# A change to a kernel

A Trainium2 kernel in raw Bass. Each change is traced through the code before it is run; then its result is given, and at the end why.

## The inputs

The reference program's inputs, by name, type and shape:

~~~text
x: float32 [8, 512, 256]
ctx_1024: float32 [8, 1024, 256]
mask_BxSxS2_bk1: bool [8, 512, 1024]
L0_xattn_Wq: float32 [256, 256]
L0_xattn_bq: float32 [256]
L0_xattn_Wk: float32 [256, 256]
L0_xattn_bk: float32 [256]
L0_xattn_Wv: float32 [256, 256]
L0_xattn_bv: float32 [256]
L0_xattn_Wo: float32 [256, 256]
L0_xattn_bo: float32 [256]
L0_ffn_Ws1: float32 [256, 1024]
L0_ffn_bs1: float32 [1024]
L0_ffn_Ws2: float32 [512, 256]
L0_ffn_bs2: float32 [256]
L0_ffn_We1: float32 [12, 256, 1536]
L0_ffn_be1: float32 [12, 1536]
L0_ffn_We2: float32 [12, 768, 256]
L0_ffn_be2: float32 [12, 256]
L0_ffn_Wr: float32 [256, 12]
L0_ffn_br: float32 [12]
~~~

## The kernel

This version passes the check below. Parts that the changes do not touch are left out, as marked.

~~~python
import concourse.bass as bass
from concourse import mybir
from contextlib import ExitStack
FP32, FP16, BF16 = mybir.dt.float32, mybir.dt.float16, mybir.dt.bfloat16
I32, U32, U8 = mybir.dt.int32, mybir.dt.uint32, mybir.dt.uint8
ALU, ACT, AX = mybir.AluOpType, mybir.ActivationFunctionType, mybir.AxisListType
P = 128
B, TQ, TK, D = 8, 512, 1024, 256
H, DH = 16, 16
QT = TQ // P
DT = D // P
N = B * TQ
# ... lines 13 to 17 left out
E, HS, HR = 12, 512, 768
# ... lines 19 to 23 left out
class Path:
    ONCE = ("cleared", "extras")
    ONLY_MASKED = ("mask_loaded", "mask_ready", "negm")
    def __init__(self, nc, ctx, name, chunks, buffers, masked, before=None):
# ... lines 28 to 30 left out
        self.per = dict(
            x_loaded=16, ctx_loaded=16 * c, res_loaded=16, mask_loaded=16, mask_ready=1,
            ln1_link=2, ve1=1, rstd1=1, xn_ready=1, xT_mm=2, xTh=2, xTl=2, q_mm=2, qf=2, qh=2, ql=2,
            cT_mm=c, cTh=c, cTl=c, k_mm=c, kf=c, kh=c, kl=c, v_mm=c, v_ready=c,
            qstk_w=32, qs_loaded=128, kstk_w=32 * c, kz_loaded=(96 if masked else 128) * c,
            s_mm=32 * c, max_done=32 * c, negm=1, mT_mm=1, mT_ready=1, m_saved=16, m_rows=32,
            st_mm=32 * c, exp_done=32 * c, pv_mm=8 * c, oT_ready=4, oX_mm=4, rec=4, on_ready=4,
            onT_mm=2, onTh=2, onTl=2, o_mm=2, res_ready=1, x1_done=2, ln2_link=2, ve2=1, rstd2=1,
            xn2_ready=1, xn2_saved=16, acc_done=1, x2T_mm=2, x2h=2, x2l=2, r_mm=1, rt_link=5,
            cleared=1, extras=16 * 2 * (buffers + max(buffers, c)))
        if before is None:
            self.passed = ctx.enter_context(nc.semaphore(f"{name}_passed"))
            self.sem = {n: ctx.enter_context(nc.semaphore(f"{name}_{n}")) for n in self.per}
            self.ahead = dict(self.per)
        else:
            self.passed, self.sem = before.passed, before.sem
            self.ahead = {n: before.ahead[n] + before.per[n] * (0 if n in self.ONLY_MASKED else 1 if n in self.ONCE else B)
                          for n in self.per}
    def start_ahead(self, eng):
        for n, s in self.sem.items():
            eng.sem_inc(s, self.ahead[n])
    def until(self, eng, name, count, alone=False):
        if isinstance(count, int) and count <= 0:
            return
        eng.wait_ge(self.sem[name], count + self.ahead[name])
        if alone and not isinstance(count, int):
# ... lines 57 to 64 stand in the diff
    sem, until, of, sem_per = path.sem, path.until, path.of, path.per
    def sb(name, shape, dt):
        return ctx.enter_context(nc.sbuf_tensor(f"{path.name}_{name}", shape, dt))
    xbuf = sb("xbuf", [P, QT, D], FP32)
    xres = sb("xres", [P, QT, D], FP32)
    xn = sb("xn", [P, QT, D], FP32)
    stats = sb("stats", [P, QT, 6], FP32)
    mv = sb("mv", [P, QT, 2], FP32)
    rstd = sb("rstd", [P, QT], FP32)
    xTh = sb("xTh", [P, DT, TQ], FP16)
# ... lines 75 to 87 left out
    V = [sb(f"V{u}", [P, 2, H, 32], FP32) for u in range(nk)]
# ... lines 89 to 106 left out
    x2l = sb("x2l", [P, DT, TQ], FP16)
# ... lines 108 to 110 left out
    topf = sb("topf", [P, QT, 2], FP32)
    if general:
        mask8 = sb("mask8", [P, QT, TK], U8)
        maskb = sb("maskb", [P, QT, TK], BF16)
    psS = [ctx.enter_context(nc.psum_tensor(f"{path.name}_psS{i}", [P, 512], FP32)) for i in range(2)]
    psT = [ctx.enter_context(nc.psum_tensor(f"{path.name}_psT{i}", [P, 512], FP32)) for i in range(2)]
    psV = [ctx.enter_context(nc.psum_tensor(f"{path.name}_psV{i}", [P, 512], FP32)) for i in range(2)]
    psM = [ctx.enter_context(nc.psum_tensor(f"{path.name}_psM{i}", [P, 512], FP32)) for i in range(2)]
    qstk, kstk = scratch["qstk"], scratch["kstk"]
    x_v = io["x"].rearrange("b (t p) d -> b p t d", p=P)
# ... lines 121 to 126 stand in the diff
        if general:
# ... lines 128 to 138 stand in the diff
    block = ctx.enter_context(nc.Block())
    @block.sync
    def _(sp):
        def until_sp(name, count):
            until(sp, name, count, alone=True)
        def load_x(b):
            until_sp("xn_ready", of("xn_ready", b, 0))
            sp.dma_start(xbuf[:], x_v[b]).then_inc(sem["x_loaded"], 16)
        def load_ctx(b, i):
            until_sp("cT_mm", of("cT_mm", b, i))
            sp.dma_start(cbuf[:], c_v[b, path.chunks[i]]).then_inc(sem["ctx_loaded"], 16)
        def load_res(b):
# ... lines 151 to 161 stand in the diff
                for s, part in enumerate((0, 1, 0)):
                    r = 64 * j + DH * s
                    src = qstk[part].rearrange("(t j r) q -> j r t q", j=2, r=DH)
# ... lines 165 to 176 stand in the diff
                for s, part in enumerate((0, 0, 1)):
                    r = 64 * j + DH * s
                    src = kstk[part].rearrange("(t j r) k -> j r t k", j=2, r=DH)
                    sp.dma_start(Kz[kv(u, i)][r:r + DH, :, j, :], src[j]).then_inc(sem["kz_loaded"], 16)
                if not general:
                    r = 64 * j + 49
                    row = scratch["kmask"][bass.ds(b, 1), path.chunks[i] * KC:(path.chunks[i] + 1) * KC]
                    sp.dma_start(Kz[kv(u, i)][r:r + MASK_ROWS, :, j, :],
                                 row.unsqueeze(1).to_broadcast([MASK_ROWS, NPAIR, KC])).then_inc(sem["kz_loaded"], 16)
        def extra_rows():
# ... lines 187 to 205 left out
        def save_xn2(b):
            until_sp("xn2_ready", of("xn2_ready", b, 1))
            sp.dma_start(keep["xn2"][:, bass.ds(b * QT, QT), :], xn2[:]).then_inc(sem["xn2_saved"], 16)
        extra_rows()
        if general:
            with sp.Fori(0, B) as b:
                until_sp("st_mm", of("st_mm", b, 0))
                sp.dma_start(mask8[:], m_v[b]).then_inc(sem["mask_loaded"], 16)
                load_x(b)
                for i in range(C):
# ... lines 216 to 222 stand in the diff
            until_sp("xn2_saved", of("xn2_saved", B, 0))
            return
# ... lines 225 to 245 stand in the diff
        held = [None, None]
        def misc(what, b, reader, k=1):
            bank = MISC[what]
            if held[bank]:
                until(pe, *held[bank])
            held[bank] = (reader, of(reader, b, k))
            return psM[bank]
        def transposes(what, b, src, done, reader):
            for dt in range(DT):
                ps = misc(f"{what}{dt}", b, reader, dt + 1)
                for t in range(QT):
                    mm = nc.tensor.transpose(ps[:, t * P:(t + 1) * P], src[:, t, dt * P:(dt + 1) * P], keep["ident"][:])
                mm.then_inc(sem[done], 1)
# ... lines 259 to 267 left out
        def xT(b):
            until(pe, "xn_ready", of("xn_ready", b, 1))
            transposes("xT", b, xn, "xT_mm", "xTl")
        def cT(b, i):
            until(pe, "ctx_loaded", of("ctx_loaded", b, 16 * (i + 1)))
            ps = misc("cT", b, "cTl", i + 1)
            for dt in range(DT):
                for t in range(2):
                    mm = nc.tensor.transpose(ps[:, dt * KC + t * P:dt * KC + (t + 1) * P],
                                             cbuf[:, t, dt * P:(dt + 1) * P], keep["ident"][:])
            mm.then_inc(sem["cT_mm"], 1)
        def q_proj(b):
            until(pe, "xTl", of("xTl", b, 2))
            for o in range(DT):
# ... lines 282 to 294 stand in the diff
                                   (lambda dt: cTh[:, dt, t * P:(t + 1) * P], lambda dt: cTl[:, dt, t * P:(t + 1) * P]),
                                   (w_cols("Wv", "h", 0, D), w_cols("Wv", "l", 0, D)), D)
            mm.then_inc(sem["v_mm"], 1)
        def scores(b, u, n):
            t, p, c = n // (NPAIR * C), n // C % NPAIR, n % C
            until(pe, "max_done", of("max_done", b, n - 1))
            out = psS[n % 2]
            mm = nc.tensor.matmul(out[:], Qs[u][:, p, t * P:(t + 1) * P], Kz[kv(u, c)][:, p, :, :],
                                  start=True, stop=not general)
            if general:
                for j in range(2):
                    mm = nc.tensor.matmul(out[:, j * KC:(j + 1) * KC], keep["negI"][:],
                                          maskb[:, t, c * KC:(c + 1) * KC], start=False, stop=(j == 1))
            mm.then_inc(sem["s_mm"], 1)
        def stacks_ready(b):
            until(pe, "qs_loaded", of("qs_loaded", b + 1, 0))
            until(pe, "kz_loaded", of("kz_loaded", b + 1, 0))
            if general:
                until(pe, "mask_ready", of("mask_ready", b, 1))
        def mT(b):
            if C == 1:
                until(pe, "max_done", of("max_done", b, 32))
            else:
                until(pe, "negm", of("negm", b, 1))
            ps = misc("mT", b, "mT_ready")
            for t in range(QT):
                mm = nc.tensor.transpose(ps[0:H, t * P:(t + 1) * P], negm[:, t, :], keep["ident"][:])
            mm.then_inc(sem["mT_mm"], 1)
# ... lines 323 to 336 left out
        def weighted(b, u, k):
            g, kb = k // (2 * C), k % (2 * C)
            until(pe, "exp_done", of("exp_done", b, 4 * k + 4))
            if k == 0:
                until(pe, "v_ready", of("v_ready", b, C))
            if kb == 0:
                until(pe, "oT_ready", of("oT_ready", b, g - 1))
            for i in range(4):
                mm = nc.tensor.matmul(psV[g % 2][32 * i:32 * i + 32, :], V[kv(u, kb // 2)][:, kb % 2, 4 * g + i, :],
# ... lines 346 to 348 left out
        def oX(b, g):
            until(pe, "oT_ready", of("oT_ready", b, g + 1))
            ps = misc(f"oX{g}", b, "on_ready", g + 1)
            for t in range(QT):
                mm = nc.tensor.transpose(ps[:, t * P:(t + 1) * P], oT[:, g % 2, t * P:(t + 1) * P], keep["ident"][:])
            mm.then_inc(sem["oX_mm"], 1)
        def onT(b):
            until(pe, "on_ready", of("on_ready", b, GROUPS))
            transposes("onT", b, on, "onT_mm", "onTl")
        def o_proj(b):
            until(pe, "onTl", of("onTl", b, 2))
            for k in range(2):
                ps = misc(f"O{k}", b, "x1_done", k + 1)
                for j in range(2):
                    lo = (2 * k + j) * P
                    mm = split_product(ps[:, j * D:(j + 1) * D],
                                       (lambda dt: onTh[:, dt, lo:lo + P], lambda dt: onTl[:, dt, lo:lo + P]),
                                       (w_cols("Wo", "h", 0, D), w_cols("Wo", "l", 0, D)), D)
                mm.then_inc(sem["o_mm"], 1)
        def x2T(b):
            until(pe, "xn2_ready", of("xn2_ready", b, 1))
            transposes("x2T", b, xn2, "x2T_mm", "x2l")
        def router(b):
            until(pe, "x2l", of("x2l", b, 2))
            ps = misc("R", b, "rt_link")
            for t in range(QT):
                mm = split_product(ps[:, t * E:(t + 1) * E],
                                   (lambda dt: x2h[:, dt, t * P:(t + 1) * P], lambda dt: x2l[:, dt, t * P:(t + 1) * P]),
# ... lines 377 to 383 stand in the diff
                held[:] = last_of(b - 1)
                xT(b)
                for i in range(C):
# ... lines 387 to 393 stand in the diff
                mT(b)
                for k in range(UNITS):
                    for i in range(4):
                        scores_T(b, 0, 4 * k + i)
                    weighted(b, 0, k)
                    if k % (2 * C) == 2 * C - 1:
                        oX(b, k // (2 * C))
                onT(b)
                o_proj(b)
                x2T(b)
                router(b)
            return
# ... lines 406 to 413 stand in the diff
        mT(0)
# ... lines 415 to 449 stand in the diff
            for dt in range(n):
                until(act, after, of(after, b, dt + 1))
                nc.scalar.activation(dst[:, dt, :], psM[MISC[f"{what}{dt}"]][:], ACT.Copy).then_inc(sem[done], 1)
        def xT_high(b):
            until(act, "q_mm", of("q_mm", b, 0))
            high("xT", xTh, b, "xT_mm", "xTh")
        def cT_high(b, i):
            until(act, "v_mm", of("v_mm", b, i))
            until(act, "cT_mm", of("cT_mm", b, i + 1))
            nc.scalar.activation(cTh[:].rearrange("p a k -> p (a k)"), psM[MISC["cT"]][:], ACT.Copy).then_inc(sem["cTh"], 1)
        def q_high(b):
            until(act, "qstk_w", of("qstk_w", b, 0))
            for o in range(DT):
                until(act, "qf", of("qf", b, o + 1))
                nc.scalar.activation(qh[:, o, :], qf[:, o, :], ACT.Copy).then_inc(sem["qh"], 1)
        def k_high(b, i):
            until(act, "kstk_w", of("kstk_w", b, 32 * i))
            until(act, "kf", of("kf", b, i + 1))
            nc.scalar.activation(kh[:].rearrange("p a k -> p (a k)"), kf[:].rearrange("p a k -> p (a k)"),
                                 ACT.Copy).then_inc(sem["kh"], 1)
        def max_T(b):
# ... lines 471 to 478 stand in the diff
                    until(act, "pv_mm", of("pv_mm", b, k + 1 - NPT // 4))
                nc.scalar.activation(PT[:, n % NPT, :], psT[n % 2][:], ACT.Exp).then_inc(sem["exp_done"], 1)
        def out_T(b, g):
            until(act, "oX_mm", of("oX_mm", b, g - 1))
            until(act, "pv_mm", of("pv_mm", b, 2 * C * (g + 1)))
            nc.scalar.activation(oT[:, g % 2, :], psV[g % 2][:], ACT.Copy).then_inc(sem["oT_ready"], 1)
        def onT_high(b):
            until(act, "o_mm", of("o_mm", b, 0))
            high("onT", onTh, b, "onT_mm", "onTh")
        def x2_high(b):
            until(act, "r_mm", of("r_mm", b, 0))
            high("x2T", x2h, b, "x2T_mm", "x2h")
        if general:
            with act.Fori(0, B) as b:
                xT_high(b)
                for i in range(C):
                    cT_high(b, i)
                    if i == 0:
                        q_high(b)
                    k_high(b, i)
                max_T(b)
                for k in range(UNITS):
                    exps(b, k)
                    if k % (2 * C) == 2 * C - 1:
                        out_T(b, k // (2 * C))
                onT_high(b)
                x2_high(b)
            return
# ... lines 507 to 532 stand in the diff
            for dt in range(DT):
                until(dve, after, of(after, b, dt + 1))
                nc.vector.tensor_tensor(dst[:, dt, :], psM[MISC[f"{what}{dt}"]][:], hi[:, dt, :],
                                        ALU.subtract).then_inc(sem[done], 1)
        def moments(b, src, st, mom, link):
            for t in range(QT):
                ins = nc.vector.bn_stats(st[:, t, :], src[:, t, :])
            ins.then_inc(sem[link], 1)
            until(dve, link, of(link, b, 1), alone=True)
            for t in range(QT):
# ... lines 543 to 549 left out
        def ln1_moments(b):
            until(dve, "x_loaded", of("x_loaded", b, 16), alone=True)
            moments(b, xbuf, stats, mv, "ln1_link")
        def ln1(b):
            until(dve, "rstd1", of("rstd1", b, 1))
            until(dve, "xT_mm", of("xT_mm", b, 0))
            normalise(xbuf, mv, rstd, xn).then_inc(sem["xn_ready"], 1)
        def xT_low(b):
            until(dve, "q_mm", of("q_mm", b, 0))
            low("xT", xTl, xTh, b, "xTh", "xTl")
        def cT_low(b, i):
            until(dve, "cTh", of("cTh", b, i + 1))
            nc.vector.tensor_tensor(cTl[:].rearrange("p a k -> p (a k)"), psM[MISC["cT"]][:],
                                    cTh[:].rearrange("p a k -> p (a k)"), ALU.subtract).then_inc(sem["cTl"], 1)
        def q_bias(b):
            for o in range(DT):
                until(dve, "ql", of("ql", b - 1, o + 1))
# ... lines 567 to 579 stand in the diff
                ins = nc.vector.tensor_tensor(V[kv(u, i)][:, t, :, 0:DH],
                                              psM[MISC["V"]][:, t * D:(t + 1) * D].rearrange("p (h r) -> p h r", h=H),
                                              keep["bv"][:].rearrange("p (h r) -> p h r", h=H), ALU.add)
            ins.then_inc(sem["v_ready"], 1)
        def maximum(b, n):
            t, p, c = n // (NPAIR * C), n // C % NPAIR, n % C
            until(dve, "s_mm", of("s_mm", b, n + 1))
            if n == 0:
                until(dve, "mT_mm", of("mT_mm", b, 0))
            src = psS[n % 2][:].rearrange("p (j k) -> p j k", j=2)
            if C == 1:
                nc.vector.tensor_reduce(negm[:, t, 2 * p:2 * p + 2], src, AX.X, ALU.max,
                                        negate=True).then_inc(sem["max_done"], 1)
            else:
                nc.vector.tensor_reduce(mx[:, t, 2 * p:2 * p + 2, c], src, AX.X, ALU.max).then_inc(sem["max_done"], 1)
        def row_max(b):
            if C > 1:
                until(dve, "max_done", of("max_done", b, 32 * C))
                nc.vector.tensor_reduce(negm[:].rearrange("p t h -> p (t h)"), mx[:].rearrange("p t h c -> p (t h) c"),
                                        AX.X, ALU.max, negate=True).then_inc(sem["negm"], 1)
        def normalised_out(b, g):
            k = MISC[f"oX{g}"]
            until(dve, "oX_mm", of("oX_mm", b, g + 1))
            src = psM[k][:].rearrange("p (t i r) -> p t i r", t=QT, i=4)
            until(dve, "on_ready", of("on_ready", b, g))
            nc.vector.reciprocal(rec[:], src[:, :, :, DH]).then_inc(sem["rec"], 1)
            until(dve, "rec", of("rec", b, g + 1))
            if g == 0:
                until(dve, "onT_mm", of("onT_mm", b, 0))
            dst = on.rearrange("p t (h r) -> p t h r", h=H)[:, :, 4 * g:4 * g + 4, :]
            nc.vector.tensor_tensor(dst, src[:, :, :, 0:DH], rec[:].unsqueeze(3).to_broadcast([P, QT, 4, DH]),
                                    ALU.mult).then_inc(sem["on_ready"], 1)
        def onT_low(b):
            until(dve, "o_mm", of("o_mm", b, 0))
            low("onT", onTl, onTh, b, "onTh", "onTl")
        def residual(b):
            until(dve, "res_ready", of("res_ready", b, 1))
            for k in range(2):
                until(dve, "o_mm", of("o_mm", b, k + 1))
                dst = xres[:, 2 * k:2 * k + 2, :].rearrange("p t d -> p (t d)")
                nc.vector.tensor_tensor(dst, psM[MISC[f"O{k}"]][:], dst, ALU.add).then_inc(sem["x1_done"], 1)
        def ln2_moments(b):
            until(dve, "x1_done", of("x1_done", b, 2), alone=True)
            moments(b, xres, stats2, mv2, "ln2_link")
        def ln2(b):
            until(dve, "rstd2", of("rstd2", b, 1))
            until(dve, "x2T_mm", of("x2T_mm", b, 0))
            until(dve, "xn2_saved", of("xn2_saved", b, 0))
            normalise(xres, mv2, rstd2, xn2).then_inc(sem["xn2_ready"], 1)
        def x2_low(b):
            until(dve, "r_mm", of("r_mm", b, 0))
            low("x2T", x2l, x2h, b, "x2h", "x2l")
        def route(b):
            until(dve, "r_mm", of("r_mm", b, 1))
            until(dve, "rt_link", of("rt_link", b, 0))
            nc.vector.tensor_tensor(lg[:], psM[MISC["R"]][:, 0:QT * E].rearrange("p (t e) -> p t e", t=QT),
                                    keep["br"][:].unsqueeze(1).to_broadcast([P, QT, E]), ALU.add).then_inc(sem["rt_link"], 1)
            until(dve, "rt_link", of("rt_link", b, 1), alone=True)
            for t in range(QT):
                ins = nc.vector.max(top[:, t, :], lg[:, t, :])
            ins.then_inc(sem["rt_link"], 1)
            until(dve, "rt_link", of("rt_link", b, 2), alone=True)
            for t in range(QT):
                ins = nc.vector.max_index(topi[:, t, :], top[:, t, :], lg[:, t, :])
            ins.then_inc(sem["rt_link"], 1)
            until(dve, "rt_link", of("rt_link", b, 3))
            nc.vector.tensor_copy(topf[:], topi[:, :, 0:2]).then_inc(sem["rt_link"], 1)
            nc.vector.tensor_tensor(keep["gap"][:, bass.ds(b * QT, QT)], top[:, :, 1], top[:, :, 0], ALU.subtract)
            until(dve, "rt_link", of("rt_link", b, 4))
# ... lines 649 to 652 left out
            ins.then_inc(sem["rt_link"], 1)
        if general:
            with dve.Fori(0, B) as b:
                until(dve, "mask_loaded", of("mask_loaded", b, 16))
                until(dve, "st_mm", of("st_mm", b, 0))
                nc.vector.tensor_copy(maskb[:], mask8[:]).then_inc(sem["mask_ready"], 1)
                ln1_moments(b)
                ln1(b)
                xT_low(b)
                for i in range(C):
# ... lines 663 to 669 stand in the diff
                for g in range(GROUPS):
                    normalised_out(b, g)
                onT_low(b)
                residual(b)
                ln2_moments(b)
                ln2(b)
                x2_low(b)
                route(b)
            return
        for b in range(2):
            ln1_moments(b)
# ... lines 681 to 720 stand in the diff
            until(pool, link, of(link, b, 2))
            until(pool, done, of(done, b, 0), alone=True)
            nc.gpsimd.tensor_scalar(rs[:], mom[:, :, 1], EPS, None, ALU.add).then_inc(sem[half], 1)
            until(pool, half, of(half, b, 1))
            nc.gpsimd.tensor_tensor(rs[:], rs[:], keep["minus_half"][:], ALU.pow).then_inc(sem[done], 1)
        def q_low(b):
            until(pool, "qstk_w", of("qstk_w", b, 0))
            for o in range(DT):
                until(pool, "qh", of("qh", b, o + 1))
                nc.gpsimd.tensor_tensor(ql[:, o, :], qf[:, o, :], qh[:, o, :], ALU.subtract).then_inc(sem["ql"], 1)
        def k_low(b, i):
            until(pool, "kstk_w", of("kstk_w", b, 32 * i))
            until(pool, "kh", of("kh", b, i + 1))
            nc.gpsimd.tensor_tensor(kl[:].rearrange("p a k -> p (a k)"), kf[:].rearrange("p a k -> p (a k)"),
                                    kh[:].rearrange("p a k -> p (a k)"), ALU.subtract).then_inc(sem["kl"], 1)
        def res_bias(b):
            until(pool, "res_loaded", of("res_loaded", b, 16))
            for t in range(QT):
                ins = nc.gpsimd.tensor_tensor(xres[:, t, :], xres[:, t, :], keep["bo"][:], ALU.add)
            ins.then_inc(sem["res_ready"], 1)
        def keep_x1(b):
            until(pool, "x1_done", of("x1_done", b, 2))
            for t in range(QT):
                ins = nc.gpsimd.tensor_tensor(keep["acc"][:, bass.ds(b * QT + t, 1), :].rearrange("p o d -> p (o d)"),
                                              xres[:, t, :], keep["bs2"][:], ALU.add)
            ins.then_inc(sem["acc_done"], 1)
        def rstd1(b):
            rstd_of(b, mv, "ln1_link", rstd, "rstd1", "ve1")
        def rstd2_(b):
            rstd_of(b, mv2, "ln2_link", rstd2, "rstd2", "ve2")
        for tile in Kz:
            nc.gpsimd.memset(tile[:], 0.0)
        for tile in V:
            nc.gpsimd.memset(tile[:, :, :, DH + 1:32], 0.0)
            ins = nc.gpsimd.memset(tile[:, :, :, DH:DH + 1], 1.0)
        ins.then_inc(sem["cleared"], 1)
        if general:
            with pool.Fori(0, B) as b:
                rstd1(b)
                q_low(b)
                for i in range(C):
                    k_low(b, i)
                res_bias(b)
                rstd2_(b)
                keep_x1(b)
# ... lines 766 to 783 stand in the diff
    inner = ExitStack()
    def sb(name, shape, dt):
        return inner.enter_context(nc.sbuf_tensor(f"setup_{name}", shape, dt))
    def sem(name):
        return ctx.enter_context(nc.semaphore(f"setup_{name}"))
    names = ["Wq", "Wk", "Wv", "Wo"]
    raw = [sb(f"raw{w}", [P, DT, D], FP32) for w in names]
    raw_r = sb("rawWr", [P, DT, E], FP32)
    raw_b = sb("raw_b", [4, P], FP32)
    mask_row = sb("mask_row", [B, TK], U8)
    kmask = sb("kmask", [B, TK], FP16)
    zeros = sb("zeros", [P, 4 * D], FP32)
    WORDS, LASTW = TK // 4, KC // 4
    mask8 = sb("mask8", [P, B, QT, WORDS], I32)
    sums = sb("sums", [P, B, WORDS], I32)
    first = sb("first", [P, B, LASTW], I32)
    first4 = sb("first4", [P, B, LASTW], I32)
    diff = sb("diff", [P, B, WORDS], I32)
# ... lines 802 to 813 left out
    def _(sp):
# ... lines 815 to 823 left out
        for b in range(B):
            sp.dma_start(first[:, b, :].bitcast(U8), io["mask"][b, 0, TK - KC:TK].partition_broadcast(P)).then_inc(mask_loaded, 16)
# ... lines 826 to 835 left out
        with sp.Fori(0, ROWS // (4 * P)) as i:
# ... lines 837 to 844 left out
    def _(pool):
# ... lines 846 to 862 left out
        pool.wait_ge(mask_loaded, 16 * (B + 1))
        for b in range(B):
# ... lines 865 to 897 left out
    def _(dve):
# ... lines 899 to 911 left out
        dve.wait_ge(mask_loaded, 16 * (B + 1))
        then(nc.vector.tensor_scalar(first4[:], first[:], 2, None, ALU.logical_shift_left))
        dve.wait_ge(summed, (QT - 1) * B)
# ... lines 915 to 946 left out
def scratch_tensors(nc):
    def dram(name, shape, dt):
        return nc.dram_tensor(name, shape, dt).ap()
    return dict(qstk=dram("qstk", [2, D, TQ], FP16), kstk=dram("kstk", [2, D, KC], FP16),
                xs=dram("expert_in", [ROWS, D], FP32), ys=dram("expert_out", [ROWS, D], FP32),
                max_rows=dram("max_rows", [H, TQ], FP16), kmask=dram("kmask_rows", [B, TK], FP16), q_rows=dram("q_rows", [DH, TQ], FP16),
# ... lines 953 to 955 left out
NBLK = (2 * N + E * (NB - 1)) // NB
# ... lines 957 to 959 left out
class Stage:
    def __init__(self, nc, ctx, name, pairs):
        self.pairs = pairs
        self.per = dict(x_loaded=16, xT_mm=1, xh=1, xl=1, h_mm=pairs, gelu=pairs, act=pairs, acth=pairs,
                        actl=pairs, y_mm=1, y_ready=1, y_stored=16)
        self.ahead = dict(self.per)
        self.passed = ctx.enter_context(nc.semaphore(f"{name}_passed"))
        self.sem = {n: ctx.enter_context(nc.semaphore(f"{name}_{n}")) for n in self.per}
    start_ahead, until, of = Path.start_ahead, Path.until, Path.of
def feed_forward(nc, io, keep, scratch, shared, expert):
# ... lines 970 to 982 left out
    first = sb("first", [P, E], FP32)
# ... lines 984 to 1030 left out
    def of(stage, name, m, k=0):
        return stage.of(name, m, k)
    def table(eng, which, e, most):
        return eng.value_load(which[0:1, bass.ds(e, 1)], min_val=0, max_val=most)
    def experts(eng, before, body):
        eng.wait_ge(table_ready, 1)
        with eng.Fori(0, E // 2) as half:
            for u in range(2):
                e = half * 2 + u
                n = table(eng, blocks_i, e, N // NB)
                at = table(eng, first_i, e, NBLK - 1)
                if before:
                    before(e, u)
                def own(t):
                    with eng.If(t < n):
                        body(u, nc.s_assert_within(at + t, 0, NBLK - 1, skip_runtime_bounds_check_because=
                                                   "t < n, and an expert's last block is within all experts' blocks"))
                with eng.Fori(0, FEW) as t:
                    own(t)
                with eng.If(n > FEW):
                    with eng.Fori(FEW, N // NB) as t:
                        own(t)
    def shared_blocks(eng, body):
        with eng.Fori(0, N // NB - 1) as m:
            body(m, True)
        body(N // NB - 1, False)
    block = ctx.enter_context(nc.Block())
    @block.sync
    def _(sp):
# ... lines 1060 to 1064 left out
        def until(stage, name, count):
            stage.until(sp, name, count, alone=True)
# ... lines 1067 to 1070 left out
        with sp.Fori(0, N // NB - 1) as m:
# ... lines 1072 to 1091 left out
    def _(pool):
        def wait_alone(sem, count):
            pool.wait_ge(sem, count)
            if not isinstance(count, int):
# ... lines 1096 to 1151 left out
        def used(e):
            done = table(pool, first_i, e - 1, NBLK)
            expert.until(pool, "y_ready", done, alone=True)
        with pool.Fori(1, E // 2 - 1) as half:
# ... lines 1156 to 1171 left out
    def _(pe):
# ... lines 1173 to 1188 left out
        def ffn(stage, m, wa, wb, more):
# ... lines 1190 to 1201 left out
            if more:
# ... lines 1203 to 1214 left out
        shared_blocks(pe, lambda m, more: ffn(shared, m, s1, s2, more))
# ... lines 1216 to 1221 left out
    def _(act):
# ... lines 1223 to 1231 left out
        def ffn(stage, m, bias, more):
# ... lines 1233 to 1246 left out
            if more:
                row_high(stage, m + 1)
        row_high(shared, 0)
        shared_blocks(act, lambda m, more: ffn(shared, m, bs1T, more))
# ... lines 1251 to 1256 left out
    def _(dve):
# ... lines 1258 to 1275 left out
        then(nc.vector.tensor_tensor(first[:], cum[:], blocks[:], ALU.subtract))
        nc.vector.tensor_copy(first_i[:, 0:E], first[:])
        then(nc.vector.tensor_copy(first_i[:, E:E + 1], cum[:, E - 1:E]))
        dve.sem_inc(table_ready, 1)
        then(nc.vector.tensor_scalar(first[:], first[:], float(NB), None, ALU.mult))
        then(nc.vector.tensor_tensor(place[:], psR[:, 0:NT * E].rearrange("p (t e) -> p t e", e=E),
                                     run[at][:, PAD - 1:PAD - 1 + NT, :], ALU.add))
        then(nc.vector.tensor_tensor(place[:], place[:], first[:].unsqueeze(1).to_broadcast([P, NT, E]), ALU.add))
# ... lines 1284 to 1295 left out
        def ffn(stage, m, bias, more, result):
# ... lines 1297 to 1311 left out
            if more:
# ... lines 1313 to 1321 left out
        shared_blocks(dve, lambda m, more: ffn(shared, m, bs1T, more, add_shared))
# ... lines 1323 to 1356 left out
_INS = dict(x="x", ctx="ctx_1024", mask="mask_BxSxS2_bk1", Wq="L0_xattn_Wq", bq="L0_xattn_bq", Wk="L0_xattn_Wk",
# ... lines 1358 to 1360 left out
def kernel(**inputs):
# ... lines 1362 to 1371 left out
    io["out"] = nc.dram_tensor("out_0_dram", (B, TQ, D), FP32, kind="ExternalOutput").ap()
# ... lines 1373 to 1375 left out
~~~

## The check

Each version is built for the chip and then run in the instruction-level simulator with its race detector on. The run must end, and the outputs must be finite and agree with the reference within bounds. A version can fail by a data race, a semaphore race, a deadlock, NaN or inf, wrong values, a read of memory that it has not written, or a refusal by the build. The simulator fills memory that was never written with NaN and refuses most reads of bytes that still belong to an earlier tile.

## Change 1, to the kernel above

~~~diff
--- before.py
+++ after.py
@@ -57,8 +57,8 @@
             eng.sem_inc(self.passed, 1)
     def of(self, name, b, k):
         return b * self.per[name] + k
-MISC = dict(oX0=0, oX1=1, oX2=0, mT=1, oX3=0, xT0=1, xT1=0, onT0=1, onT1=0, cT=1, O0=0, O1=1,
-            Q0=0, Q1=1, K=0, V=1, x2T0=0, x2T1=1, R=0)
+MISC = dict(oX3=1, cT=0, xT0=1, xT1=0, onT0=1, onT1=0, oX0=1, K=0, O0=1, O1=0, Q0=1, Q1=0,
+            mT=1, oX1=0, x2T0=1, x2T1=0, oX2=1, V=0, R=1)
 def attention(nc, path, io, keep, scratch):
     ctx = ExitStack()
     C, NB, general = path.nc_, path.buffers, path.masked
@@ -121,6 +121,7 @@
     c_v = io["ctx"].rearrange("b (c t p) d -> b c p t d", p=P, t=2)
     m_v = io["mask"].rearrange("b (t p) k -> b p t k", p=P)
     UNITS = 2 * C * GROUPS
+    SCORES = (0, 0, 7, 7, 6, 6, 6, 0)
     def kv(u, c):
         return c if general else u
     def batches(eng, body):
@@ -128,11 +129,14 @@
             with eng.Fori(0, B) as b:
                 body(b, 0)
             return
-        with eng.Fori(0, B // 2 - 1) as pair:
-            body(pair * 2, 0)
+        body(0, 0)
+        with eng.Fori(0, (B - 4) // 2) as pair:
             body(pair * 2 + 1, 1)
-        body(B - 2, 0)
-        body(B - 1, 1)
+            body(pair * 2 + 2, 0)
+        for b in range(B - 3, B):
+            body(b, b % 2)
+    def first(b):
+        return isinstance(b, int) and b == 0
     def follows(b, n):
         return not isinstance(b, int) or b + n < B
     nc.disable_value_cache = general
@@ -151,11 +155,12 @@
             until_sp("acc_done", of("acc_done", b, 0))
             until_sp("xn2_ready", of("xn2_ready", b, 0))
             sp.dma_start(xres[:], x_v[b]).then_inc(sem["res_loaded"], 16)
-        def stack_q(b, u):
+        def write_q(b):
             until_sp("qs_loaded", of("qs_loaded", b, 0))
             for part, (tile, done) in enumerate(((qh, "qh"), (ql, "ql"))):
                 until_sp(done, of(done, b, DT))
                 sp.dma_start(qstk[part].rearrange("(o p) q -> p o q", p=P), tile[:]).then_inc(sem["qstk_w"], 16)
+        def stack_q(b, u):
             until_sp("qstk_w", of("qstk_w", b, 32))
             until_sp("st_mm", of("st_mm", b - NB + 1, 0))
             for j in range(2):
@@ -165,12 +170,13 @@
                     sp.dma_start(Qs[u][r:r + DH, :, :], src[j]).then_inc(sem["qs_loaded"], 16)
                 r = 64 * j + 48
                 sp.dma_start(Qs[u][r:r + 1, :, :], scratch["zero_row"][:, 0:NPAIR, :]).then_inc(sem["qs_loaded"], 16)
-        def stack_k(b, u, i):
+        def write_k(b, i):
             n = sem_per["kz_loaded"] // C
             until_sp("kz_loaded", of("kz_loaded", b, n * i))
             for part, (tile, done) in enumerate(((kh, "kh"), (kl, "kl"))):
                 until_sp(done, of(done, b, i + 1))
                 sp.dma_start(kstk[part].rearrange("(o p) k -> p o k", p=P), tile[:]).then_inc(sem["kstk_w"], 16)
+        def stack_k(b, u, i):
             until_sp("kstk_w", of("kstk_w", b, 32 * (i + 1)))
             until_sp("st_mm", of("st_mm", b - NB + 1, 0))
             for j in range(2):
@@ -216,7 +222,9 @@
                     load_ctx(b, i)
                     if i == 0:
                         load_res(b)
+                        write_q(b)
                         stack_q(b, 0)
+                    write_k(b, i)
                     stack_k(b, 0, i)
                 max_rows(b, 0)
                 save_xn2(b)
@@ -225,21 +233,31 @@
         for b in range(2):
             load_x(b)
             load_ctx(b, 0)
-            stack_q(b, b)
-            stack_k(b, b, 0)
+            write_q(b)
+            write_k(b, 0)
+            if b == 0:
+                stack_q(b, b)
+                stack_k(b, b, 0)
+        load_x(2)
+        load_ctx(2, 0)
         max_rows(0, 0)
         def slot(b, u):
+            if follows(b, 1):
+                stack_q(b + 1, 1 - u)
+                stack_k(b + 1, 1 - u, 0)
+            if follows(b, 3):
+                load_x(b + 3)
+                load_ctx(b + 3, 0)
             if follows(b, 2):
-                load_x(b + 2)
-                load_ctx(b + 2, 0)
+                write_k(b + 2, 0)
+                write_q(b + 2)
+            if not first(b):
+                save_xn2(b - 1)
             load_res(b)
             if follows(b, 1):
                 max_rows(b + 1, 1 - u)
-            if follows(b, 2):
-                stack_q(b + 2, u)
-                stack_k(b + 2, u, 0)
-            save_xn2(b)
         batches(sp, slot)
+        save_xn2(B - 1)
         until_sp("xn2_saved", of("xn2_saved", B, 0))
     @block.tensor
     def _(pe):
@@ -282,13 +300,14 @@
                 ps = misc(f"Q{o}", b, "qf", o + 1)
                 split_product(ps[:], (w_cols("Wq", "h", o * P, P), w_cols("Wq", "l", o * P, P)),
                               (lambda dt: xTh[:, dt, :], lambda dt: xTl[:, dt, :]), TQ).then_inc(sem["q_mm"], 1)
-        def kv_proj(b, i):
+        def k_proj(b, i):
             until(pe, "cTl", of("cTl", b, i + 1))
             ps = misc("K", b, "kf", i + 1)
             for o in range(DT):
                 mm = split_product(ps[:, o * KC:(o + 1) * KC], (w_cols("Wk", "h", o * P, P), w_cols("Wk", "l", o * P, P)),
                                    (lambda dt: cTh[:, dt, :], lambda dt: cTl[:, dt, :]), KC)
             mm.then_inc(sem["k_mm"], 1)
+        def v_proj(b, i):
             ps = misc("V", b, "v_ready", i + 1)
             for t in range(2):
                 mm = split_product(ps[:, t * D:(t + 1) * D],
@@ -377,7 +396,7 @@
                                    (w_cols("Wr", "h", 0, E), w_cols("Wr", "l", 0, E)), E)
             mm.then_inc(sem["r_mm"], 1)
         def last_of(b):
-            return [("rt_link", of("rt_link", b, 1)), ("x2l", of("x2l", b, 2))]
+            return [("x2l", of("x2l", b, 2)), ("rt_link", of("rt_link", b, 1))]
         until(pe, "extras", sem_per["extras"])
         if general:
             with pe.Fori(0, B) as b:
@@ -387,7 +406,8 @@
                     cT(b, i)
                     if i == 0:
                         q_proj(b)
-                    kv_proj(b, i)
+                    k_proj(b, i)
+                    v_proj(b, i)
                 stacks_ready(b)
                 for n in range(32 * C):
                     scores(b, 0, n)
@@ -406,8 +426,9 @@
         for b in range(2):
             xT(b)
             cT(b, 0)
+            k_proj(b, 0)
             q_proj(b)
-            kv_proj(b, 0)
+            v_proj(b, 0)
         stacks_ready(0)
         for n in range(32):
             scores(0, 0, n)
@@ -415,35 +436,55 @@
         for bank in held:
             until(pe, *bank)
         def slot(b, u):
-            held[:] = last_of(b - 1)
+            if not isinstance(b, int) or b == B - 3:
+                held[:] = [("v_ready", of("v_ready", b + 1, 1)), ("rt_link", of("rt_link", b - 2, 1))]
+            done = 0
             for i in range(4):
                 scores_T(b, u, i)
-            if follows(b, 1):
-                stacks_ready(b + 1)
             for k in range(UNITS):
-                for i in range(4):
-                    if k + 1 < UNITS:
+                if k == 2 and follows(b, 1):
+                    stacks_ready(b + 1)
+                more = SCORES[k] if follows(b, 1) else 0
+                for i in range(max(4, more)):
+                    if i < 4 and k + 1 < UNITS:
                         scores_T(b, u, 4 * (k + 1) + i)
-                    if follows(b, 1):
-                        scores(b + 1, 1 - u, 4 * k + i)
+                    if i < more:
+                        scores(b + 1, 1 - u, done + i)
+                done += more
                 weighted(b, u, k)
-                if k in (3, 5, 7):
-                    oX(b, (k - 3) // 2)
-            if follows(b, 1):
-                mT(b + 1)
-            oX(b, 3)
+                if k == 0 and not first(b):
+                    oX(b - 1, 3)
+                if k == 0 and follows(b, 2):
+                    cT(b + 2, 0)
+                if k == 1 and follows(b, 2):
+                    xT(b + 2)
+                if k == 2 and not first(b):
+                    onT(b - 1)
+                if k == 3:
+                    oX(b, 0)
+                if k == 3 and follows(b, 2):
+                    k_proj(b + 2, 0)
+                if k == 4 and not first(b):
+                    o_proj(b - 1)
+                if k == 5 and follows(b, 2):
+                    q_proj(b + 2)
+                if k == 6 and follows(b, 1):
+                    mT(b + 1)
+                if k == 6:
+                    oX(b, 1)
+                if k == 6 and not first(b):
+                    x2T(b - 1)
+            oX(b, 2)
             if follows(b, 2):
-                xT(b + 2)
-            onT(b)
-            if follows(b, 2):
-                cT(b + 2, 0)
-            o_proj(b)
-            if follows(b, 2):
-                q_proj(b + 2)
-                kv_proj(b + 2, 0)
-            x2T(b)
-            router(b)
+                v_proj(b + 2, 0)
+            if not first(b):
+                router(b - 1)
         batches(pe, slot)
+        oX(B - 1, 3)
+        onT(B - 1)
+        o_proj(B - 1)
+        x2T(B - 1)
+        router(B - 1)
     @block.scalar
     def _(act):
         def high(what, dst, b, after, done, n=DT):
@@ -471,8 +512,8 @@
             until(act, "m_rows", of("m_rows", b, 0))
             until(act, "mT_mm", of("mT_mm", b, 1))
             nc.scalar.activation(mT16[:], psM[MISC["mT"]][0:H, :], ACT.Copy).then_inc(sem["mT_ready"], 1)
-        def exps(b, k):
-            for i in range(4):
+        def exps(b, k, these=range(4)):
+            for i in these:
                 n = 4 * k + i
                 until(act, "st_mm", of("st_mm", b, n + 1))
                 if i == 0:
@@ -507,26 +548,33 @@
         for b in range(2):
             xT_high(b)
             cT_high(b, 0)
+            k_high(b, 0)
             q_high(b)
-            k_high(b, 0)
         max_T(0)
         def slot(b, u):
             for k in range(UNITS):
-                exps(b, k)
+                exps(b, k, (0, 1))
+                if k == 1 and follows(b, 2):
+                    cT_high(b + 2, 0)
+                if k == 2 and follows(b, 2):
+                    xT_high(b + 2)
+                if k == 3 and not first(b):
+                    onT_high(b - 1)
+                if k == 7 and follows(b, 1):
+                    max_T(b + 1)
+                if k == 7 and not first(b):
+                    x2_high(b - 1)
+                exps(b, k, (2, 3))
                 if k in (2, 4, 6):
                     out_T(b, (k - 2) // 2)
+                if k == 4 and follows(b, 2):
+                    k_high(b + 2, 0)
+                if k == 6 and follows(b, 2):
+                    q_high(b + 2)
             out_T(b, 3)
-            if follows(b, 1):
-                max_T(b + 1)
-            if follows(b, 2):
-                xT_high(b + 2)
-            onT_high(b)
-            if follows(b, 2):
-                cT_high(b + 2, 0)
-                q_high(b + 2)
-                k_high(b + 2, 0)
-            x2_high(b)
         batches(act, slot)
+        onT_high(B - 1)
+        x2_high(B - 1)
     @block.vector
     def _(dve):
         def low(what, dst, hi, b, after, done):
@@ -567,13 +615,14 @@
                 until(dve, "q_mm", of("q_mm", b, o + 1))
                 nc.vector.tensor_scalar(qf[:, o, :], psM[MISC[f"Q{o}"]][:], keep["bqk"][:, o:o + 1], DH ** -0.5,
                                         ALU.add, ALU.mult).then_inc(sem["qf"], 1)
-        def k_bias(b, u, i):
+        def k_bias(b, i):
             until(dve, "kl", of("kl", b, i))
             until(dve, "k_mm", of("k_mm", b, i + 1))
             for o in range(DT):
                 ins = nc.vector.tensor_scalar(kf[:, o, :], psM[MISC["K"]][:, o * KC:(o + 1) * KC],
                                               keep["bqk"][:, 2 + o:3 + o], None, ALU.add)
             ins.then_inc(sem["kf"], 1)
+        def v_bias(b, u, i):
             until(dve, "pv_mm", of("pv_mm", b - NB + 1, 0))
             until(dve, "v_mm", of("v_mm", b, i + 1))
             for t in range(2):
@@ -663,7 +712,8 @@
                     cT_low(b, i)
                     if i == 0:
                         q_bias(b)
-                    k_bias(b, 0, i)
+                    k_bias(b, i)
+                    v_bias(b, 0, i)
                 for n in range(32 * C):
                     maximum(b, n)
                 row_max(b)
@@ -681,40 +731,62 @@
             ln1(b)
             xT_low(b)
             cT_low(b, 0)
+            k_bias(b, 0)
             q_bias(b)
-            k_bias(b, b, 0)
+            v_bias(b, b, 0)
         for n in range(32):
             maximum(0, n)
-        row_max(0)
         def slot(b, u):
+            done = 0
+            if follows(b, 2):
+                ln1_moments(b + 2)
+                ln1(b + 2)
             for k in range(UNITS):
-                if follows(b, 1):
-                    for i in range(4):
-                        maximum(b + 1, 4 * k + i)
-                if k in (3, 5, 7):
-                    normalised_out(b, (k - 3) // 2)
-                if k == 4 and follows(b, 2):
-                    ln1_moments(b + 2)
-                if k == 6 and follows(b, 2):
-                    ln1(b + 2)
-            if follows(b, 1):
-                row_max(b + 1)
-            normalised_out(b, 3)
+                more = SCORES[k] if follows(b, 1) else 0
+                for i in range(more):
+                    if i == 2:
+                        between(b, k)
+                    maximum(b + 1, done + i)
+                if more <= 2:
+                    between(b, k)
+                done += more
+            if not first(b):
+                x2_low(b - 1)
+            normalised_out(b, 2)
             if follows(b, 2):
-                xT_low(b + 2)
-            onT_low(b)
+                v_bias(b + 2, u, 0)
+            if not first(b):
+                route(b - 1)
+        def between(b, k):
+            if not first(b):
+                if k == 1:
+                    normalised_out(b - 1, 3)
+                if k == 3:
+                    onT_low(b - 1)
+                if k == 5:
+                    residual(b - 1)
+                    ln2_moments(b - 1)
+                if k == 6:
+                    ln2(b - 1)
+            if k in (4, 7):
+                normalised_out(b, (k - 4) // 3)
             if follows(b, 2):
-                cT_low(b + 2, 0)
-            residual(b)
-            ln2_moments(b)
-            if follows(b, 2):
-                q_bias(b + 2)
-            ln2(b)
-            if follows(b, 2):
-                k_bias(b + 2, u, 0)
-            x2_low(b)
-            route(b)
+                if k == 1:
+                    cT_low(b + 2, 0)
+                if k == 2:
+                    xT_low(b + 2)
+                if k == 4:
+                    k_bias(b + 2, 0)
+                if k == 6:
+                    q_bias(b + 2)
         batches(dve, slot)
+        normalised_out(B - 1, 3)
+        onT_low(B - 1)
+        residual(B - 1)
+        ln2_moments(B - 1)
+        ln2(B - 1)
+        x2_low(B - 1)
+        route(B - 1)
     @block.gpsimd
     def _(pool):
         def rstd_of(b, mom, link, rs, done, half):
@@ -766,18 +838,25 @@
             return
         for b in range(2):
             rstd1(b)
+            k_low(b, 0)
             q_low(b)
-            k_low(b, 0)
         def slot(b, u):
             if follows(b, 2):
                 rstd1(b + 2)
-            res_bias(b)
-            rstd2_(b)
+            if not first(b):
+                res_bias(b - 1)
+            if follows(b, 2):
+                k_low(b + 2, 0)
+            if not first(b):
+                rstd2_(b - 1)
             if follows(b, 2):
                 q_low(b + 2)
-                k_low(b + 2, 0)
-            keep_x1(b)
+            if not first(b):
+                keep_x1(b - 1)
         batches(pool, slot)
+        res_bias(B - 1)
+        rstd2_(B - 1)
+        keep_x1(B - 1)
     nc.disable_value_cache = False
     ctx.close()
 def setup(nc, ctx, io, keep, scratch, path_list):
~~~

### Trace

1. The hunks in order.
- MISC: reassigns the two psM banks. Bank 0 holds cT, xT1, onT1, K, O1, Q1, oX1, x2T1, V. Bank 1 holds oX3, xT0, onT0, oX0, O0, Q0, mT, x2T0, oX2, R.
- SCORES: scores per unit, (0,0,7,7,6,6,6,0).
- batches: b=0 is a static body, then Fori gives b=1..4, then 5, 6, 7 are static. `first(b)` is true only for the integer 0.
- SP: stack_q and stack_k split into write_* (qstk, kstk) and stack_*; loads move to b+3; save_xn2 moves to b-1.
- PE: kv_proj split; last_of entries swapped; the tail of batch b-1 moves into slot b; `held` is reset only for non-integer b or b == B-3.
- ACT, DVE, Pool: same tail shift; k before q; row_max(0) dropped; `between` added; epilogues for B-1.

2. Counts. SCORES sums to 0+0+7+7+6+6+6+0 = 32, and PE and DVE carry `done` alike: units 2 to 6 cover 0-6, 7-13, 14-19, 20-25, 26-31. With C == 1 the body of row_max is under `if C > 1`, so dropping it here loses nothing; `max_done` at 32 gates mT. The slots are b=0; 1,2; 3,4; 5,6,7, with u = b % 2 throughout.

3. Prologue: can it stall? PE issues xT0[1], xT1[0], cT[0], K[0], Q0[1], Q1[0], V[0]. K waits cTl; Q1 waits kf; V waits qf 2. DVE runs xT_low, cT_low, k_bias, q_bias, v_bias, which is the same order. ACT has k_high before q_high, and Pool k_low before q_low. SP does write_q then write_k; neither result is needed by an earlier one. SP's write_q(1) waits qs_loaded of batch 0, which stack_q(0) has already issued. No cycle.

4. Does a middle slot deadlock (b=3)?
- k=0: oX(2,3) waits the old R reader, and cT(5) waits v_ready(4,1). v_bias(4) needs pv_mm(3,0), that is batch 2 finished; met.
- k=1: xT0 waits on_ready(2,4), given by DVE at k=1, where SCORES is 0, so it is not behind a score. xT1 waits cTl; ACT's cT_high follows exps (0,1) of k=1, whose scores_T belong to PE's k=0.
- k=2: onT0 waits xTl. DVE reaches xT_low after maxima 0 and 1, which PE issued earlier at k=2.
- k=3: PE's score 10 waits max_done 9, behind onT_low, which needs onT_high; ACT reaches that after exps 12 and 13, already scored. K[0] waits onTl 2, from the same `between`.
- k=4: O0 waits on_ready(3,1), after maxima 14 and 15, both issued at PE k=4. O1 waits kf, in that same `between`.
- k=5: Q0 waits x1_done(2,1); Pool's res_bias(2) comes before k_low(5).
- k=6: mT waits all 32 maxima and qf 1; oX(3,1) waits qf 2; x2T0 waits mT_ready, which ACT gives after exps 28 and 29, scored already at k=6. x2T1 waits on_ready(3,2), DVE k=7, with no score ahead.
- End: oX2 waits x2l 1, V waits x2l 2, R waits on_ready(3,3). All advance. SP's save_xn2(2) and load_res(3) wait on events of this slot that do not need max_rows(4). No deadlock appears.

5. Buffers moved earlier. load_x(b+3) waits `xn_ready` of b+2 and load_ctx(b+3) waits `cT_mm` of b+2. write_k(b+2) waits `kz_loaded` through b+1, issued at the top of the same slot. cTh is rewritten only after `v_mm` of b+1; cTl follows cTh. load_res(b) waits `xn2_ready` and `acc_done` of b-1. `on` for group 0 waits `onT_mm` of b-1, issued at k=2 before DVE's k=4. These are ordered by printed lines.

6. `held` across slot boundaries. In a middle slot the last user of bank 0 is V(b+2) and of bank 1 is R(b-1). The next slot, b' = b+1, sets `("v_ready", of("v_ready", b + 1, 1)), ("rt_link", of("rt_link", b - 2, 1))`: V(b'+1) and R(b'-2). Both match. At b'=5: V(6) and R(3), issued in slot 4. Also matching. Slots 6 and 7 carry `held` on from trace time.

7. Does it match entering slot 1? Slot 0 is the odd one: `if not first(b): router(b - 1)` omits R, and x2T, O0 and onT are omitted too. So bank 1 ends with mT(1), then oX(0,2); the recorded reader is on_ready(0,3). Bank 0 ends with V(2), as expected. Slot 1 has a non-integer b, so `held[:]` replaces on_ready(0,3) with rt_link(-1,1). Its count is -5+1 = -4; plus the 5 of `ahead` it is 1, already met by start_ahead. A later path has a larger `ahead`, and the result is the same: the wait is empty on this trip.

8. What then protects oX(0,3)? It is PE's first psM use in slot 1, at k=0 before cT(3), and it writes bank 1. normalised_out(0,2), the tail of DVE's slot 0, reads bank 1 in the reciprocal and again in the multiply.
- oX's own wait is `oT_ready` (0,4). out_T(0,3) waits `oX_mm` (0,2) and `pv_mm` (0,8): PE events only.
- weighted(1,0) waits exp_done, v_ready(1,1) from the prologue, and oT_ready(0,3).
- max_rows(1) follows load_res(0), whose waits are trivial at b=0, and write_q(2), which needs ql(2). That traces to DVE's q_bias at k=6, ahead of normalised_out(0,2).
- V(2) in slot 0 waited on_ready(0,2), one group short.
- The wait that would cover it, v_ready(2,1) for cT(3), comes after oX(0,3) in PE order.

9. The body of scores_T is left out, so any wait there is unseen; its visible inputs (Qs, Kz, mask rows, psT) give no reason to wait on `on_ready`. No printed line orders DVE's reads before PE's write. The Trainium skill's PSUM page says a TensorE write and a VectorE read in one bank and quadrant must be separated by a semaphore, because the hardware does not arbitrate. The two accesses overlap in columns.

10. Weighing. Score counts, bank order within slots, and buffer reuse hold. The fault is the seam between static slot 0 and the first loop trip: the reset assumes a router that slot 0 skipped. It is unordered on every schedule, though by timing DVE may usually finish first, which would leave values right. The forecast is a data race on psM bank 1 between normalised_out(0,2) and oX(0,3).

Verdict before the run: it fails with a data race (chance of passing: 7 in 100).

### Result

The version failed with a data race.

~~~text
PsumBankConflict: PSUM bank conflict (core 0): PE WRITE(fast_psM1) and the earlier DVE READ(fast_psM1) both use PSUM bank 7, partitions 0-31, and nothing orders them: the earlier instruction is DVE instruction #143 and engine PE is only synchronized with DVE instructions through #141.
Prior Instruction I-4275 : DVE TensorTensor wait:S[fast_rec]>=7 out=[dt.float32@fast_on_set+128:[[1024, 128], [256, 4], [1, 64]]] in=[dt.float32@fast_psM1_set:[[512, 128], [32, 16], [1, 16]], dt.float32@fast_rec_set:[[16, 128], [1, 16], [0, 16]]] op=AluOpType.mult  update:S[fast_on_ready]++1
Current Instruction I-1280 :  PE Matmult wait:S[fast_rt_link]>=R[PE_tmp_1277] out=[dt.float32@fast_psM1_set:[[512, 128], [1, 128]]] in=[dt.float32@ident_set:[[128, 128], [1, 128]], dt.float32@fast_oT_set+512:[[1024, 128], [1, 128]]] start_tensor_calc=True stop_tensor_calc=True is_transpose=True tile_size=(128, 128) tile_position=(0, 0) 
~~~

## Trying a fix

Steps 7 to 9 found this: I-1280, `oX(0, 3)`, waits only on `fast_rt_link`, while DVE I-4275 is the multiply of `normalised_out(0, 2)` reading `fast_psM1`. A repair must add `on_ready` (0, 3) on PE; the reset of `held` still suits later trips, so it stays.

~~~diff
--- before.py
+++ after.py
@@ -454,4 +454,5 @@
                 weighted(b, u, k)
                 if k == 0 and not first(b):
+                    until(pe, "on_ready", of("on_ready", b - 1, 3))
                     oX(b - 1, 3)
                 if k == 0 and follows(b, 2):
~~~

At b = 1 the wait counts three `on_ready` increments of batch 0, so both DVE reads precede PE's write. In later slots DVE gives that count before the `rt_link` increment already awaited, and PE issued `oX(b - 1, 2)` a slot earlier, so no cycle arises. No tile or semaphore is added, only a PE count register. The remaining risk is a second fault behind the first, in left-out lines; the other printed bank handovers match. Chance of passing: 85 in 100.

The patched version passed the check.

The run confirms the added `on_ready` wait; the patched version was not run on a chip. It cures the race. In later slots `rt_link` covers the wait, so no overlap is given up. The try's "waits only on `fast_rt_link`" is false for `oX(0, 3)`: its first line also waits `oT_ready`, though that gives PE no order after the DVE reads. Its "must add `on_ready` (0, 3)" is too strict: a PE wait on `v_ready` (2, 1) ahead of `oX(0, 3)` would also order the pair, because `v_bias(2)` follows `normalised_out(0, 2)` in DVE order. No other printed place needs mending.

## Why change 1 failed

Deciding rule: TensorE and VectorE accesses to one PSUM bank and quadrant need a semaphore between them, from the Trainium skill's PSUM page; the message enforces it. Before the change every slot ran `router(b)` and `held` was drained ahead of the first, so `last_of(b - 1)` was always true. That page says hardware does not arbitrate, so an overlap on a chip would raise `PSUM_COLLISION` and can return wrong data.

The trace in hindsight. The forecast was right, by the true cause. Steps 7 and 8 decided it, and step 8's pair is exactly the message's.

Step 4 is false at "PE's score 10 waits max_done 9, behind onT_low". Count 9 covers maxima 0 to 8; unit 3 runs 7 and 8 before `between`, so score 10 is ahead of `onT_low`. Score 11, needing count 10, is the first behind it. The no-deadlock conclusion survives.

Step 9 left the body of `scores_T` open; the message settles that nothing there orders the pair. The patched version's pass supports the deadlock count in step 4 and the buffer orders in step 5. No second fault showed.

To carry over. When a software-pipelined loop gets a peeled first trip and resets its bank-reader bookkeeping on loop entry, recount each bank's last user for the peeled trip with its skipped stages, and evaluate the reset wait numerically for the first loop trip.
